# A change to a kernel

A Trainium2 kernel in raw Bass. Each change is traced through the code before it is run; then its result is given, and at the end why.

## The inputs

From the reference program:

~~~python
kernel_name = 'mk_metaformer_d2_conv_nhwc768_r4_6e9143'
~~~

The reference program's inputs, by name, type and shape:

~~~text
x: float32 [8, 16, 16, 192]
L0_conv_w_qkv: float32 [576, 192]
L0_conv_b_qkv: float32 [576]
L0_conv_w_proj: float32 [192, 192]
L0_conv_b_proj: float32 [192]
L0_ffn_Wg: float32 [32, 192]
L0_ffn_e_bias: float32 [32]
L0_ffn_W_gate_up: float32 [32, 192, 928]
L0_ffn_W_down: float32 [32, 464, 192]
L0_ffn_Wsg: float32 [192, 928]
L0_ffn_Wsu: float32 [192, 928]
L0_ffn_Wsd: float32 [928, 192]
L1_conv_Wq: float32 [192, 192]
L1_conv_bq: float32 [192]
L1_conv_Wk: float32 [192, 192]
L1_conv_bk: float32 [192]
L1_conv_Wv: float32 [192, 192]
L1_conv_bv: float32 [192]
L1_conv_Wo: float32 [192, 192]
L1_conv_bo: float32 [192]
L1_ffn_norm1_w: float32 [192]
L1_ffn_w_qkv: float32 [192, 288]
L1_ffn_w_out: float32 [192, 192]
L1_ffn_norm2_w: float32 [192]
L1_ffn_w_router: float32 [192, 16]
L1_ffn_w_gate_up: float32 [16, 192, 768]
L1_ffn_w_down: float32 [16, 384, 192]
~~~

## The kernel

This version passes the check below. Parts that the changes do not touch are left out, as marked.

~~~python
from contextlib import ExitStack
import numpy as np
import concourse.bass as bass
from concourse import mybir
P = 128
B, IMG, C = 8, 16, 192
NT = B * IMG * IMG // P
TOK = NT * P
NH, HD = 12, 16
WIN = 7
KC, KP, KH = 2, C // 2, C - P
E0, I0, IS0, TOP0, CAP = 32, 464, 928, 6, 48
SLOT = 64
NPAIR = E0 // 2
# ... lines 15 to 17 left out
E1, FF, NKV = 16, 384, 3
REP = NH // NKV
DC1 = FF // P
NSORT = 2 * TOK // P + E1
# ... lines 22 to 27 left out
WRING = 6
TURN = 12
# ... lines 30 to 33 left out
GUW1 = 3 * FF
# ... lines 35 to 55 left out
def constants():
# ... lines 57 to 88 left out
    for n, at in enumerate((token // IMG, token % IMG)):
        lies[:, :, n] = axis == at[:, :, None]
        first = start[at][:, :, None]
# ... lines 92 to 141 left out
def build(nc, d, out):
    ctx = ExitStack()
    with ctx:
# ... lines 145 to 150 left out
        def cst(name):
            at, n = CF[name]
            return cf[:, at:at + n]
# ... lines 154 to 156 left out
        ident = cst("ident")
# ... lines 158 to 171 left out
        R = sb("R", [P, RALL])
# ... lines 173 to 186 left out
        def half(k):
            return slice(k * KH, (k + 1) * KH)
# ... lines 189 to 246 left out
        ids_f = sb("ids_f", [P, NPAIR])
        ids_i = sb("ids_i", [P, NPAIR], I32)
# ... lines 249 to 253 left out
        hTs_words = sb("hTs_words", [P, 2 * 4 * P])
# ... lines 255 to 258 left out
        xf = xs_words[:, :].rearrange("p (r c) -> p r c", r=WRING)
# ... lines 260 to 267 left out
        xcT = R[:, at:at + KC * 2 * P].rearrange("p (k t) -> p k t", k=KC)[0:KP, :, :]
        at += KC * 2 * P
        mT = R[:, at:at + KC * 2 * P].rearrange("p (k t) -> p k t", k=KC)[0:KP, :, :]
        at += KC * 2 * P
# ... lines 272 to 274 left out
        w1_ring = [R[:, at + j * W1:at + (j + 1) * W1] for j in range(WRING)]
        at += WRING * W1
        y_back = R[:, at:at + 2 * NT * C].rearrange("p (k n c) -> p k n c", k=2, n=NT)
        assert at + 2 * NT * C <= RALL - 4 * FF
# ... lines 279 to 281 left out
        xsT = sb("xsT", [P, 2, KC, P])
        wslot = sb("wslot", [P, NPAIR, 2])
        wsl = sb("wsl", [P, NPAIR])
        y_f = sb("y_f", [P, 2, C])
        counts = sb("counts", [P, 6, E1])
        cmp = sb("cmp", [P, E1, 16])
        cmp2 = sb("cmp2", [P, NSORT, E1])
        cmp3 = sb("cmp3", [P, NSORT, E1])
# ... lines 290 to 293 left out
        tile_e = sb("tile_e", [P, NSORT])
        tile_ei = sb("tile_ei", [P, NSORT], I32)
        tile_b = sb("tile_b", [P, NSORT])
        tile_bi = sb("tile_bi", [P, NSORT], I32)
        empty = cmp2[:, :, :].rearrange("p a b -> p (a b)")[:, 0:ROW1]
        place_i = sb("place_i", [P, 2], I32)
        second = sb("second", [P, WRING])
        places = sb("places", [P, WRING])
# ... lines 302 to 307 stand in the diff
        PT, OB = [T0, T1], [O0, O1]
        LOGITS, RANKS = M1[:, 2 * C:2 * C + 2 * E1], M1[:, 2 * C + 2 * E1:2 * C + 4 * E1]
        TOTAL = M1[:, 2 * C + 4 * E1:2 * C + 5 * E1]
        def score_bank(a, u):
# ... lines 312 to 317 stand in the diff
        sorted_x = nc.dram_tensor("sorted_x", [(NBLOCK + 4) * P, ROW1], F32)
        token_y = nc.dram_tensor("token_y", [2 * TOK + 2 * P, C], F32)
        rows0_t = rows0[:, :].rearrange("(i t p) c -> i p t c", t=2, p=P)
        S = {}
        def s(name):
            if name not in S:
                S[name] = sem(name)
            return S[name]
# ... lines 326 to 341 left out
            eng.wait_ge(psem(name, a), count(a, name, i, k))
        for n in ("cf_loaded", "cb_loaded", "x0_loaded", "x1_loaded", "x_loaded", "wqkv_loaded", "wproj_loaded", "router_loaded",
                  "shared_loaded", "wsd_loaded", "wc_loaded",
# ... lines 345 to 355 stand in the diff
            s(f"b_rows{j}")
        for j in range(RING):
# ... lines 358 to 362 left out
        for j in range(WRING):
            s(f"w1_loaded{j}")
        for j in range(WRING):
# ... lines 366 to 409 left out
        def split_qk(a, i, link):
# ... lines 411 to 415 left out
            def part(side, at, n=1):
# ... lines 417 to 420 left out
            def first():
# ... lines 422 to 434 left out
            def places_k():
                nc.vector.tensor_copy(one(1, 2), one(1, 1))
                nc.vector.tensor_copy(part(1, 3, 2), part(1, 0).to_broadcast([P, nk, 2, HD])).then_inc(psem("parts"), 1)
# ... lines 438 to 598 left out
        def attention_act(act, a, i, before={}, last=lambda: None, turned=lambda: None):
            def gather_o(t):
                await_(act, a, "pv", i, NB * (t + 1))
                nc.scalar.activation(oT[:, t, :], OB[t][:, 0:NB * P], ACT.Copy).then_inc(psem("ot"), 1)
            for u in range(a.n + 2):
# ... lines 604 to 615 left out
                if u >= 2 and u % 2 == 1:
# ... lines 617 to 620 left out
                    copies_pt(lambda dst, src: nc.scalar.activation(dst, src, ACT.Copy), a, v).then_inc(psem("pta"), 1)
# ... lines 622 to 649 left out
        def transpose_pair(pe, src, bank=M0):
# ... lines 651 to 655 left out
        def copy_pair(dst, bank=M0):
# ... lines 657 to 695 left out
        def turns(eng, n, body, first=0):
            with eng.Fori(first, n - 1) as i:
                body(i, True)
            body(n - 1, False)
# ... lines 700 to 703 left out
        def two(psum_cols):
            return psum_cols.rearrange("p (t c) -> p t c", t=2)
# ... lines 706 to 725 left out
        def chunked(w):
            return w.rearrange("(p k) n -> p k n", k=KC)
        @block.sync
        def _(sp):
# ... lines 730 to 737 left out
            sp.dma_start(wg0[:, :, :], d["L0_ffn_Wg"].rearrange("p (k n) -> p k n", k=KC)).then_inc(s("router_loaded"), 16)
# ... lines 739 to 746 left out
            for j in range(2):
                load_gate_up(j)
                load_down(j)
# ... lines 750 to 756 stand in the diff
                sp.dma_start(rows0_t[bass.ds(i, 1), :, :, :].rearrange("a p t c -> (a p) t c"), row0)\
                    .then_inc(s("row_stored"), 16)
                sp.dma_start(sz[bass.ds(i, 1)].rearrange("a p n c -> (a p) n c"),
                             empty.unsqueeze(1).to_broadcast([P, E1 * REG // B, ROW1])).then_inc(s("zeroed"), 16)
# ... lines 761 to 765 left out
            for j0 in range(RING, NPAIR, 2):
                last = min(j0 + 2, NPAIR)
                for j in range(j0, last):
                    sp.wait_ge(s(f"b_gu{(j - RING) % 2}"), 2 * ((j - RING) // 2) + 2)
                    load_gate_up(j)
                for j in range(j0, last):
                    sp.wait_ge(s("b_y"), (j - RING) // 2 + 1)
# ... lines 773 to 775 left out
            def load_weights(t, j, ready=lambda: None):
                expert = sp.value_load(tile_ei[0:1, bass.ds(t, 1)], min_val=0, max_val=E1 - 1)
                ready()
                sp.dma_start(w1_ring[j], d["ffn1_w"][bass.ds(expert, 1)].rearrange("a p w -> (a p) w"))\
                    .then_inc(s(f"w1_loaded{j}"), 16)
            def load_rows(t, j, ready=lambda: None):
                block = sp.value_load(tile_bi[0:1, bass.ds(t, 1)], min_val=0, max_val=NBLOCK - 1)
                ready()
                sp.dma_start(xf[:, j, :], sx[bass.ds(block, 1)].rearrange("a p c -> (a p) c"))\
                    .then_inc(s(f"f_loaded{j}"), 16)
            sp.wait_ge(s("e_tiles"), 1)
            load_weights(0, 0)
            sp.wait_ge(s("scattered"), 64 * (B - 1))
            for t in (0, 1):
                load_rows(t, t)
            for t in (1, 2):
                load_weights(t, t)
            for t in (2, 3):
                load_rows(t, t)
            load_weights(3, 3)
            for t in (4, 5):
                load_rows(t, t)
# ... lines 798 to 821 stand in the diff
                sp.wait_ge(s(f"f_stored{r}"), 16 * (NSORT // 2))
            for b in range(BACK):
                n0, n1 = b * NT // BACK, (b + 1) * NT // BACK
# ... lines 825 to 827 left out
            for n in range(NT):
                sp.wait_ge(s("g_out"), n + 1)
                sp.dma_start(o[:, n, :], x_all[:, n, :]).then_inc(s("stored"), 16)
            sp.wait_ge(s("stored"), 16 * NT)
        @block.gpsimd
        def _(pool):
            def root(link, src, eps, dst=rstd):
                link(nc.gpsimd.tensor_tensor(dst[:, :], src, cst("neg")[:, eps:eps + 2], ALU.add))
                return nc.gpsimd.tensor_tensor(dst[:, :], dst[:, :], cst("neg")[:, 0:2], ALU.pow)
# ... lines 837 to 842 left out
            def a_body(i, more):
                link = Links(pool, s("a_pool"), i, 2)
                link.base = link.base + 1
                if more:
                    a_root(link, 2 * i + 2, EPS6)
                    a_root(link, 2 * i + 3, EPS5)
# ... lines 849 to 855 stand in the diff
                                        in_offset=bass.IndirectOffsetOnAxis(ids_i[:, j:j + 1], 0))\
                    .then_inc(s(f"b_rows{j // 2}"), 16)
            pool.wait_ge(s("a_done"), B + 1)
# ... lines 859 to 869 left out
            def c_onehot(i, t):
                for j in range(NPAIR):
                    ins = nc.gpsimd.tensor_scalar(comb_s[i % 2][:, t, j, :], cst("iota_tok"), ids_rel[:, j:j + 1], None,
# ... lines 873 to 875 left out
                link(nc.gpsimd.tensor_tensor(ids_rel[:, :], ids_rel[:, :], cst("back").to_broadcast([P, NPAIR]),
                                             ALU.add))
            def c_scatter(m):
                pool.wait_ge(s("c_slots"), m + 1)
                for k in range(2):
                    for t in range(2):
                        pool.indirect_dma_start(out=sorted_x[:, :],
                                                out_offset=bass.IndirectOffsetOnAxis(slots_i[:, k, t:t + 1], 0),
                                                in_=m_row[:, t, :], in_offset=None).then_inc(s("scattered"), 16)
            for t in range(2):
                c_onehot(0, t)
            pool.wait_ge(s("b_y"), 6)
# ... lines 888 to 891 left out
            pool.wait_ge(s("zeroed"), 16 * (B + 1))
# ... lines 893 to 909 left out
            def f_body(n, more):
                for r in range(2):
                    t = 2 * n + r
                    pool.wait_ge(s("f_yc"), t + 3)
                    nc.gpsimd.tensor_tensor(scratch[:, 25:26], cst("back"), cst("back"), ALU.add).then_inc(s("f_go"), 1)
                    pool.indirect_dma_start(out=token_y[:, :],
                                            out_offset=bass.IndirectOffsetOnAxis(place_i[:, r:r + 1], 0),
                                            in_=y_f[:, r, :], in_offset=None).then_inc(s(f"f_stored{r}"), 16)
                    pool.wait_ge(s("f_go"), t + 1)
# ... lines 919 to 923 left out
        def _(act):
# ... lines 925 to 929 left out
            def a_body(i, more):
                attention_act(act, NEIGH, i, last=lambda: a_head(i + 1, i + 2))
                act.wait_ge(s("a_tT"), i + 1)
                nc.scalar.activation(xnT_all[:, :, :], M0[:, :].rearrange("p (k t) -> p k t", k=KC), ACT.Copy)\
                    .then_inc(s("a_tTc"), 1)
                act.wait_ge(s("a_logits"), i + 1)
                nc.scalar.activation(expl[:, :, :], two(M1[:, 0:2 * E0]), ACT.Exp, scale=-1.0).then_inc(s("a_expl"), 1)
# ... lines 937 to 946 left out
            def b_rows(jj):
                act.wait_ge(s("b_xT"), jj + 1)
                nc.scalar.activation(xsT[:, :, :, :], M0[:, :].rearrange("p (r k t) -> p r k t", r=2, k=KC),
                                     ACT.Copy).then_inc(s("b_xTc"), 1)
            b_rows(0)
            def b_body(jj, more):
# ... lines 953 to 958 left out
                nc.scalar.activation(hTs[0:DP0, 0, :], PT[0][0:DP0, :], ACT.Copy).then_inc(s("b_hTc0"), 1)
            for jj in range(NPAIR // 2):
                b_body(jj, jj + 1 < NPAIR // 2)
            def w_head(m):
                act.wait_ge(s("w_xT"), m + 1)
                copy_pair(headT, M1 if m == 1 else S0).then_inc(s("w_xTc"), 1)
            def c_head(m):
                act.wait_ge(s("c_xT"), m + 1)
                copy_pair(xcT, M0 if m else O0).then_inc(s("c_xTc"), 1)
            def m_head(m):
                act.wait_ge(s("m_xT"), m + 1)
                copy_pair(mT, M1).then_inc(s("m_xTc"), 1)
# ... lines 971 to 976 left out
            def c_raw(m):
                for t in range(2):
                    await_(act, CAUSAL, "qkv", m, t + 1)
                    nc.scalar.activation(qkv_c[:, t, :], OB[t][:, 0:18 * HD], ACT.Copy).then_inc(s("c_raw"), 1)
# ... lines 981 to 1027 left out
            w_head(0)
            for i in range(-1, B):
                c_window(i)
# ... lines 1031 to 1041 stand in the diff
            for t in range(2):
                f_silu(t, t)
# ... lines 1044 to 1060 stand in the diff
                nc.vector.memset(v[:, :, :, 0:HD], 0.0)
                nc.vector.memset(v[:, :, :, HD:HD + 1], 1.0)
                nc.vector.memset(v[:, :, :, HD + 1:HV], 0.0)
# ... lines 1064 to 1072 left out
            ahead = [("a_done", 1), ("row_stored", 16), ("b_yc", 1), ("f_yc", 2)]
# ... lines 1074 to 1080 left out
            dve.wait_ge(s("x0_loaded"), 16)
            run(a_norm(link, 0, 1))
            dve.wait_ge(s("cb_loaded"), 16)
# ... lines 1084 to 1091 stand in the diff
            conv_v_dve(dve, NEIGH, brow, 0)
            for side in range(2):
# ... lines 1094 to 1100 stand in the diff
            dve.wait_ge(s("x1_loaded"), 16)
            def a_tail(link, i):
                dve.wait_ge(s("a_shared"), i + 1)
                link(nc.vector.tensor_tensor(image_x(i), image_x(i), two(M1[:, 0:2 * C]), ALU.add))
                dve.wait_ge(s("a_ids"), i + 1)
                link(nc.vector.tensor_tensor(ids_acc[:, :, :], ids_acc[:, :, :],
                                             M1[:, IDS:IDS + 3 * NPAIR].rearrange("p (j n) -> p j n", n=3), ALU.add))
                link(nc.vector.tensor_scalar(tokinfo[:, :, 0], tokinfo[:, :, 0], 2.0, None, ALU.add))
                nc.vector.memset(scratch[:, 15:16], 0.0).then_inc(s("a_done"), 1)
            def a_body(i, more, first=False):
                link = Links(dve, s("a_link"), i, LINKS["A"])
                link.base = link.base + (A_FIRST if first else A_FIRST - A_TAIL)
                between = {}
                if more:
# ... lines 1115 to 1119 left out
                if not first:
                    a_tail(link, i - 1)
                await_(dve, NEIGH, "proj", i, 1)
                link(nc.vector.tensor_tensor(image_x(i), image_x(i), two(T0[:, 0:2 * C]), ALU.add))
                ln_stats(link, i, s("a_var"))
                dve.wait_ge(s("a_rstd"), 2 * i + (3 if more else 2))
                dve.wait_ge(s("row_stored"), 16 * i + 16)
                ln_apply(row0, i).then_inc(s("a_tn"), 1)
                if more:
# ... lines 1129 to 1132 left out
                if first:
# ... lines 1134 to 1158 left out
                for g in range(GP):
# ... lines 1160 to 1162 left out
                    if g == 1:
                        dve.wait_ge(s("a_pos"), i + 1)
                        link(nc.vector.tensor_tensor(pos[:, :, :], two(M1[:, POS:POS + 2 * E0]), sig[:, :, :], ALU.add))
                    if g in (1, 2):
                        t = g - 1
                        nc.vector.tensor_tensor(onehot[t][:, :, 0:CAP],
                                                cst("iota_slot").unsqueeze(1).to_broadcast([P, E0, CAP]),
                                                pos[:, t, :].unsqueeze(2).to_broadcast([P, E0, CAP]), ALU.is_equal)\
                            .then_inc(s("a_onehot"), 1)
                if more:
# ... lines 1173 to 1175 left out
                if more and not first:
                    link.end()
            a_body(0, True, True)
            turns(dve, B, a_body, first=1)
            dve.wait_ge(s("a_ids"), B)
            nc.vector.tensor_tensor(ids_acc[:, :, :], ids_acc[:, :, :],
                                    M1[:, IDS:IDS + 3 * NPAIR].rearrange("p (j n) -> p j n", n=3), ALU.add)\
                .then_inc(s("b_link"), 1)
            dve.wait_ge(s("b_link"), 1)
            nc.vector.scalar_tensor_tensor(ids_f[:, :], ids_acc[:, :, 0], float(P), ids_acc[:, :, 1], ALU.mult, ALU.add)\
# ... lines 1186 to 1192 stand in the diff
            def slot_weights(j0, j1, n):
                for step, ins in enumerate((
                        lambda: nc.vector.tensor_tensor(wslot[:, j0:j1, :], pair_w(j0, j1),
                                                        cst("half").unsqueeze(1).to_broadcast([P, j1 - j0, 2]), ALU.mult),
                        lambda: nc.vector.tensor_tensor(wsl[:, j0:j1], wslot[:, j0:j1, 0], wslot[:, j0:j1, 1], ALU.add),
                        lambda: nc.vector.tensor_tensor(wsl[:, j0:j1], wsl[:, j0:j1], ids_acc[:, j0:j1, 2], ALU.mult))):
                    ins().then_inc(s("b_weights"), 1)
                    dve.wait_ge(s("b_weights"), 3 * n + step + 1)
            def b_body(jj, more):
                link = Links(dve, s("b_done"), jj, LINKS["B"])
# ... lines 1203 to 1208 left out
                nc.vector.tensor_copy(hTs[0:DP0, 1, :], PT[1][0:DP0, :]).then_inc(s("b_hTc1"), 1)
                dve.wait_ge(s("b_y"), jj + 1)
                link(nc.vector.tensor_tensor(y_f[:, :, :], two(M1[:, 0:2 * C]),
                                             wsl[:, bass.ds(2 * jj, 2)].unsqueeze(2).to_broadcast([P, 2, C]), ALU.mult))
                def part(k):
                    return y0_all[:, bass.ds(2 * jj, 2), k, :]
                nc.vector.memset(scratch[:, 14:15], 0.0).then_inc(s("b_yc"), 1)
                link(nc.vector.tensor_copy(part(0), y_f[:, :, :]))
                link(nc.vector.tensor_tensor(y_f[:, :, :], y_f[:, :, :], part(0), ALU.subtract))
                link(nc.vector.tensor_copy(part(1), y_f[:, :, :]))
                link(nc.vector.tensor_tensor(part(2), y_f[:, :, :], part(1), ALU.subtract))
                link.end()
            first_of = {0: (0, 2), 1: (2, HP), HP // 2: (HP, NPAIR)}
            for jj in range(NPAIR // 2):
                if jj in first_of:
                    j0, j1 = first_of[jj]
                    for n in range(j0 // 2, j1 // 2):
                        dve.wait_ge(s(f"b_rows{n}"), 32)
                    slot_weights(j0, j1, list(first_of).index(jj))
# ... lines 1228 to 1231 left out
            def combine(m):
                dve.wait_ge(s("c_comb"), 2 * m + 2)
                link(nc.vector.tensor_tensor(image_x(m), image_x(m), two((T1 if m == 1 else M1)[:, 0:2 * C]), ALU.add))
# ... lines 1235 to 1257 left out
            def m_rows(m):
                if m:
                    dve.wait_ge(s("scattered"), 64 * m)
                nc.vector.tensor_scalar(m_row[:, :, TOKC], m_row[:, :, TOKC], 2.0 * P, None, ALU.add)
                rms(1, "h", m, m_row, "c_mr")
            def rotate(m, t):
# ... lines 1264 to 1267 left out
                for wait, dst, tab in ((link.inc, rope_c, "cos"), (link, rope_s, "sin")):
                    wait(nc.vector.tensor_tensor(dst, raw, cst(tab)[:, t * HD:(t + 1) * HD].unsqueeze(1)
# ... lines 1270 to 1312 left out
            def weights(i):
                link(nc.vector.tensor_tensor(wsum[:, :, 0], top8[:, :, 0, 7], top8[:, :, 1, 7], ALU.add))
                link(nc.vector.reciprocal(wsum[:, :, 1], wsum[:, :, 0]))
                for k in range(2):
                    ins = nc.vector.tensor_tensor(w12_all[:, 2 * i:2 * i + 2, k], top8[:, :, 1 - k, 7],
                                                  wsum[:, :, 1], ALU.mult)
                ins.then_inc(s("c_done"), 1)
            def sorted_rows(i):
                def chosen(k):
                    return mask12_all[:, 2 * i:2 * i + 2, k, :]
                dve.wait_ge(s("c_rank"), i + 1)
                link(nc.vector.tensor_tensor(slot_g[:, :, :], two(RANKS),
                                             cst("regions").unsqueeze(1).to_broadcast([P, 2, E1]), ALU.add))
                link.inc(nc.vector.tensor_tensor(slot_m[:, 0, :, :], slot_g[:, :, :], chosen(1), ALU.mult))
                link.inc(nc.vector.tensor_tensor(slot_m[:, 1, :, :], slot_g[:, :, :], chosen(0), ALU.mult))
                link(nc.vector.tensor_tensor(slot_m[:, 2, :, :], chosen(1),
                                             cst("experts").unsqueeze(1).to_broadcast([P, 2, E1]), ALU.mult))
                link(nc.vector.tensor_reduce(slots[:, :, :], slot_m[:, :, :, :], AX, ALU.add))
                link.inc(nc.vector.tensor_copy(m_row[:, :, C:TOKC], m_row[:, :, P:C]))
                link.inc(nc.vector.tensor_copy(m_row[:, :, FIRST], slots[:, 2, :]))
                link(nc.vector.tensor_tensor(slots[:, 1, :], slots[:, 1, :], slots[:, 0, :], ALU.subtract))
                nc.vector.tensor_copy(slots_i[:, :, :], slots[:, 0:2, :]).then_inc(s("c_slots"), 1)
# ... lines 1335 to 1418 left out
            def elink(ins, wait=True):
                done[0] += 1
                ins.then_inc(s("e_link"), 1)
                if wait:
                    dve.wait_ge(s("e_link"), done[0])
# ... lines 1424 to 1437 left out
            def entered(t0, n):
                elink(nc.vector.tensor_reduce(tile_e[:, 0:n], cmp2[:, 0:n, :], AX, ALU.add))
                elink(nc.vector.tensor_scalar(tile_ei[:, t0:t0 + n], tile_e[:, 0:n], float(E1 - 1), None, ALU.min), False)
                nc.vector.memset(scratch[:, 9:10], 0.0).then_inc(s("e_tiles"), 1)
                elink(nc.vector.tensor_scalar(tile_n[:, t0:t0 + n], tile_e[:, 0:n], float(E1 - 1), 1.0, ALU.min, ALU.add))
            def first_full():
                dve.wait_ge(s("zeroed"), 16 * (B + 1))
# ... lines 1445 to 1449 left out
            def first_blocks():
                compared(EARLY)
                elink(nc.vector.tensor_tensor(tile_b[:, 0:EARLY], tile_b[:, 0:EARLY], cst("sorted")[:, 0:EARLY], ALU.add))
# ... lines 1453 to 1458 left out
            def rest_sums():
# ... lines 1460 to 1462 left out
            def rest_blocks():
                elink(nc.vector.tensor_tensor(counts[:, 2, :], counts[:, 2, :], early[:, 1:E1 + 1], ALU.subtract), False)
                elink(nc.vector.tensor_tensor(counts[:, 3, :], ahead_by[:, :], counts[:, 1, :], ALU.subtract))
                compared(NSORT - EARLY)
            def rest_done():
                n = NSORT - EARLY
                elink(nc.vector.tensor_tensor(tile_b[:, 0:n], tile_b[:, 0:n], cst("sorted")[:, 0:n], ALU.add))
                elink(nc.vector.tensor_scalar(tile_bi[:, EARLY:NSORT], tile_b[:, 0:n], early[:, 1:2], float(NBLOCK - 1),
# ... lines 1471 to 1486 left out
                c_causal(i)
            def f_place(t, j, k):
# ... lines 1489 to 1496 stand in the diff
                dve.wait_ge(s("f_silu"), t + 1)
                nc.vector.tensor_tensor(h1[:, j % 4, :], h1[:, j % 4, :], GU[j % 2][1][:, 0:FF], ALU.mult)\
                    .then_inc(s("f_h"), 1)
            causal_sums(B - 1)
            for t in range(2):
                f_place(t, t, 0)
            m_rows(B - 1)
            for t in range(2):
                f_mult(t, t)
            for t in range(2, 4):
                f_place(t, t, 0)
            highest_logit(B - 1)
            probabilities(B - 1)
            highest()
            strike()
# ... lines 1512 to 1537 stand in the diff
                n0, n1 = b * NT // BACK, (b + 1) * NT // BACK
                for k in range(2):
                    for n in range(n0, n1):
                        ins = nc.vector.scalar_tensor_tensor(x_all[:, n, :], y_back[:, k, n, :], w12_all[:, n, k:k + 1],
                                                             x_all[:, n, :], ALU.mult, ALU.add)
                        ins.then_inc(s("g_out" if k else "g_link"), 1)
                    if k == 0:
                        dve.wait_ge(s("g_link"), n1)
        @block.tensor
        def _(pe):
# ... lines 1548 to 1550 left out
                pe.wait_ge(s("a_xn"), i + 1)
                transpose_pair(pe, xn, S0).then_inc(s("a_xT"), 1)
            a_head(0)
# ... lines 1554 to 1560 stand in the diff
            project(pe, NEIGH, wproj, 0)
            pe.wait_ge(s("router_loaded"), 16 * 2)
            pe.wait_ge(s("shared_loaded"), 16)
            pe.wait_ge(s("wsd_loaded"), 16)
            def a_body(i, more):
                if more:
# ... lines 1567 to 1571 left out
                ins.then_inc(s("a_tT"), 1)
                if more:
                    conv_v_pe(pe, NEIGH, headT, wqkv, i + 1)
                pe.wait_ge(s("a_done"), i + 1)
                pe.wait_ge(s("a_tTc"), i + 1)
                for t in range(2):
                    for k in range(KC):
                        rows = rows_of(k, 0)
                        ins = nc.tensor.matmul(M1[:, t * E0:(t + 1) * E0], xnT_all[rows, k, t * P:(t + 1) * P],
                                               wg0[rows, k, :], start=(k == 0), stop=(k == KC - 1))
                ins.then_inc(s("a_logits"), 1)
                def gates(g):
                    for k in range(KC):
                        for c in range(2):
                            for part in range(2):
                                rows, at = rows_of(k, part), (2 * g + c) * DP0
                                ins = nc.tensor.matmul(GATE[g % 3][part][0:DP0, c * 256:(c + 1) * 256],
                                                       wsgu[rows, 2 if k else part, at:at + DP0], xnT_all[rows, k, :],
                                                       start=(k == 0 and c == 0), stop=(k == 1 and c == 1))
                    ins.then_inc(s("a_gu"), 1)
                def positions():
                    pe.wait_ge(s("a_mask"), i + 1)
                    tri, ones = cstb("tri"), cstb("ones")
                    at = M1[:, POS:POS + E0]
                    nc.tensor.matmul(at, tri, mask_b[:, 0, :], start=True, stop=False)
                    nc.tensor.matmul(at, ones, before0[:, :], start=False, stop=True)
                    at = M1[:, POS + E0:POS + 2 * E0]
# ... lines 1599 to 1601 left out
                def slot_ids(j0, j1):
# ... lines 1603 to 1651 left out
            def b_rows(jj):
                pe.wait_ge(s(f"b_rows{jj}"), 32)
                if jj:
                    pe.wait_ge(s("b_xTc"), jj)
                for r in range(2):
                    ins = transpose_rows(slot_row(2 * jj + r)[:, 0:C], r * 256, r * 256 + P)
                ins.then_inc(s("b_xT"), 1)
            def b_gate_up(jj):
                for r in range(2):
# ... lines 1661 to 1663 left out
                    if r == 0:
                        pe.wait_ge(s("b_xTc"), jj + 1)
# ... lines 1666 to 1680 left out
            def b_body(jj, more):
# ... lines 1682 to 1689 left out
                pe.wait_ge(s("b_yc"), jj + 1)
# ... lines 1691 to 1701 left out
                ins.then_inc(s("b_y"), 1)
# ... lines 1703 to 1706 left out
            pe.wait_ge(s("b_done"), LINKS["B"] * (NPAIR // 2))
# ... lines 1708 to 1725 left out
            def m_head(m):
                pe.wait_ge(s("c_mr"), m + 1)
                if m + 3 < B:
                    pe.wait_ge(s("w_var"), m + 4)
                transpose_pair(pe, m_row, M1).then_inc(s("m_xT"), 1)
# ... lines 1731 to 1740 left out
            def logits(m):
                pe.wait_ge(s("m_xTc"), m + 1)
                for t in range(2):
                    for k in range(KC):
                        ins = nc.tensor.matmul(LOGITS[:, t * E1:(t + 1) * E1], mT[:, k, t * P:(t + 1) * P],
                                               wr1[:, k, :], start=(k == 0), stop=(k == KC - 1))
                ins.then_inc(s("c_logits"), 1)
            def ranks(m):
                pe.wait_ge(s("c_masks"), m + 1)
                if m + 2 >= B:
                    nc.tensor.matmul(TOTAL, cstb("ones"), before_all[:, 2 * m + 2, :], start=True, stop=True)
                for t in range(2):
                    rank = RANKS[:, t * E1:(t + 1) * E1]
                    nc.tensor.matmul(rank, cstb("tri"), mask12_all[:, 2 * m + t, 0, :], start=True, stop=False)
                    ins = nc.tensor.matmul(rank, cstb("ones"), before_all[:, 2 * m + t, :], start=False, stop=True)
                ins.then_inc(s("c_rank"), 1)
# ... lines 1757 to 1804 left out
            def c_causal(i):
# ... lines 1806 to 1816 left out
                if i + 1 == B:
                    extra[0] = lambda: ranks(i - 1)
                elif i >= 1:
                    extra[1] = lambda: logits(i - 1)
                    extra[(10, "transposed")] = lambda: ranks(i - 1)
# ... lines 1822 to 1830 left out
            c_comb(1, 0, NPAIR, T1)
            w_head(0)
            c_comb(1, NPAIR, NPAIR + 4, T1)
# ... lines 1834 to 1836 left out
            c_comb(1, NPAIR + 4, 2 * NPAIR, T1)
            transpose_qk(pe, WINDOW, 0)
            w_head(1, M1)
# ... lines 1840 to 1898 stand in the diff
          "shared_dn": (P, SC * C), "ffn0_gu": (NPAIR, P, GUW0), "ffn0_dn": (NPAIR, P, DNW0),
          "L1_conv_w": (C, 3 * C), "L1_conv_Wo": (C, C), "brow1": (P, 4 * C), "L1_ffn_w_qkv": (C, 18 * HD),
# ... lines 1901 to 1911 left out
def kernel(**inputs):
# ... lines 1913 to 1927 left out
    ffn1_w = np.concatenate([gu[:, :P, :], np.concatenate([gu[:, P:, :FF], gu[:, P:, FF:]], 1),
                             dn.reshape(E1, DC1, P, C).transpose(0, 2, 1, 3).reshape(E1, P, DC1 * C)], 2)
# ... lines 1930 to 1953 left out
~~~

## The check

Each version is built for the chip and then run in the instruction-level simulator with its race detector on. The run must end, and the outputs must be finite and agree with the reference within bounds. A version can fail by a data race, a semaphore race, a deadlock, NaN or inf, wrong values, a read of memory that it has not written, or a refusal by the build. The simulator fills memory that was never written with NaN and refuses most reads of bytes that still belong to an earlier tile.

## Change 1, to the kernel above

~~~diff
--- before.py
+++ after.py
@@ -302,6 +302,7 @@
         tile_n = sb("tile_n", [P, NSORT])
         early = sb("early", [P, E1 + 2])
         ahead_by = sb("ahead_by", [P, E1])
+        h1T = hTs_words[:, 0:2 * FF].rearrange("p (r f) -> p r f", r=2)
         h1 = R[:, RALL - 4 * FF:RALL].rearrange("p (r f) -> p r f", r=4)
         BK = [ctx.enter_context(nc.psum_tensor(f"bank{j}", [P, 512], F32)) for j in range(8)]
         S0, S1, T0, T1, O0, O1, M0, M1 = BK
@@ -312,6 +313,7 @@
             return ((M0, S0, S1) if a is CAUSAL else (S0, S1, M0))[u % 3]
         POS, IDS = 2 * C, 2 * C + 2 * E0
         GU = [(S0, S1), (O0, O1)]
+        XT, HT, Y = T0[:, 0:2 * P], T1[:, 0:FF], M0[:, 0:C]
         GATE = [(T0, T1), (O0, O1), (S0, S1)]
         GP = SC // 2
         rows0 = nc.dram_tensor("rows0", [TOK, C + E0], F32)
@@ -345,11 +347,11 @@
                   "wf_loaded", "row_stored", "set",
                   "a_var", "a_rstd", "a_xn", "a_tn", "a_xT", "a_xTc", "a_logits", "a_expl", "a_mask", "a_pos",
                   "a_onehot", "a_ids", "a_gu", "a_silu", "a_h", "a_shared", "a_row", "a_link", "a_pool", "a_done",
-                  "b_idf", "b_weights", "b_link", "b_done",
+                  "b_weights", "b_link", "b_done",
                   "c_onehot", "c_comb", "c_link", "c_var", "c_u", "c_ss", "c_rstd", "c_xn", "c_xT", "c_xTc",
-                  "c_mr", "a_tT", "a_tTc", "b_xT", "b_xTc", "b_y", "b_yc", "f_xT", "f_xTc", "f_y", "f_yc", "f_gu", "f_silu", "f_h", "f_link", "f_stored0", "f_stored1",
+                  "c_mr", "a_tT", "a_tTc", "b_xT", "b_xTc", "b_y", "b_yc", "f_xT", "f_xTc", "f_y", "f_yc", "f_gu", "f_silu", "f_h", "f_hT", "f_hTc", "f_stored0", "f_stored1",
                   "c_logits", "c_negmax", "c_expl", "c_pool", "c_masks", "c_rank", "c_slots", "c_done", "w_var", "w_rstd", "w_xn", "w_xT", "w_xTc", "c_raw", "m_xT", "m_xTc",
-                  "e_link", "e_tiles", "scattered", "zeroed", "f_place", "f_go", "e_empty", "g_link", "g_out", "stored",
+                  "e_link", "e_tiles", "scattered", "zeroed", "f_place", "f_go", "g_link", "g_out", "stored",
                   "back0", "back1", "back2", "back3"):
             s(n)
         for j in range(NPAIR // 2):
@@ -750,7 +752,7 @@
             for dst, src in ((wqkvf, chunked(d["L1_ffn_w_qkv"])), (wof, chunked(d["L1_ffn_w_out"])),
                              (norm_w, d["norm_w"]), (wr1, chunked(d["L1_ffn_w_router"]))):
                 sp.dma_start(dst[:, :, :], src).then_inc(s("wf_loaded"), 16)
-            sp.wait_ge(s("set"), 1)
+            sp.wait_ge(s("set"), 2)
             sp.dma_start(sx[NBLOCK - 1], empty).then_inc(s("zeroed"), 16)
             with sp.Fori(0, B) as i:
                 sp.wait_ge(s("a_row"), i + 1)
@@ -798,24 +800,24 @@
             for t in (4, 5):
                 load_weights(t, t)
             def rows_ahead(t, j):
-                load_rows(t + WRING, j, lambda: (sp.wait_ge(s("f_xT"), t + 1), sp.wait_ge(s("f_place"), t + 1)))
-            for t in range(WRING):
+                load_rows(t + WRING, j, lambda: (sp.wait_ge(s("f_xT"), t + 1), sp.wait_ge(s("f_place"), 2 * t + 2)))
+            for t in range(4):
                 rows_ahead(t, t)
             for t in range(WRING):
+                if t + 4 < WRING:
+                    rows_ahead(t + 4, t + 4)
                 load_weights(t + WRING, t, lambda: sp.wait_ge(s("f_y"), t + 1))
             sp.wait_ge(s("e_tiles"), 2)
             sp.wait_ge(s("scattered"), 64 * B)
             for t in range(EARLY - WRING, WRING + 4):
                 rows_ahead(t, t % WRING)
             def f_body(n, more, j0=0):
-                for j in range(j0, TURN, 2):
-                    for r in range(2):
-                        if more or j + r + 4 + WRING < TURN:
-                            rows_ahead(n * TURN + j + r + 4, (j + r + 4) % WRING)
-                    for r in range(2):
-                        t = n * TURN + j + r
-                        if more or j + r + WRING < TURN:
-                            load_weights(t + WRING, (j + r) % WRING, lambda: sp.wait_ge(s("f_y"), t + 1))
+                for j in range(j0, TURN):
+                    t = n * TURN + j
+                    if more or j + 4 + WRING < TURN:
+                        rows_ahead(t + 4, (j + 4) % WRING)
+                    if more or j + WRING < TURN:
+                        load_weights(t + WRING, j % WRING, lambda: sp.wait_ge(s("f_y"), t + 1))
             f_body(0, True, WRING)
             turns(sp, NSORT // TURN, f_body, first=1)
             for r in range(2):
@@ -849,7 +851,7 @@
                 else:
                     a_root(link, 2 * i + 2, EPS5)
             turns(pool, B, a_body)
-            pool.wait_ge(s("b_idf"), 1)
+            pool.wait_ge(s("b_link"), 3)
             pool.wait_ge(s("row_stored"), 16 * B + 16)
             for j in range(NPAIR):
                 pool.indirect_dma_start(out=slot_row(j), out_offset=None, in_=rows0[:, :],
@@ -1031,11 +1033,16 @@
                 c_causal(i)
             def f_rows(t, j):
                 act.wait_ge(s("f_xT"), t + 1)
-                nc.scalar.activation(xsT[:, j % 2, :, :], PT[j % 2][:, 0:2 * P].rearrange("p (k t) -> p k t", k=KC),
+                nc.scalar.activation(xsT[:, j % 2, :, :], XT.rearrange("p (k t) -> p k t", k=KC),
                                      ACT.Copy).then_inc(s("f_xTc"), 1)
             def f_silu(t, j):
                 act.wait_ge(s("f_gu"), t + 1)
                 nc.scalar.activation(h1[:, j % 4, :], GU[j % 2][0][:, 0:FF], ACT.Silu).then_inc(s("f_silu"), 1)
+            def f_turned(t, j, first=False):
+                act.wait_ge(s("f_hT"), t + 1)
+                if not first:
+                    act.wait_ge(s("f_y"), t - 1)
+                nc.scalar.activation(h1T[:, j % 2, :], HT, ACT.Copy).then_inc(s("f_hTc"), 1)
             for t in range(2):
                 f_rows(t, t)
             squares("h", B - 1)
@@ -1044,17 +1051,19 @@
             for t in range(2, 4):
                 f_rows(t, t)
             m_head(B - 1)
+            f_turned(0, 0, True)
             router(B - 1)
-            def f_body(n, more):
-                for j in range(0, TURN, 2):
+            def f_body(n, more, first=False):
+                for j in range(TURN):
                     t = n * TURN + j
-                    for r in (2, 3):
-                        if more or j + r < TURN:
-                            f_silu(t + r, j + r)
-                    for r in (4, 5):
-                        if more or j + r < TURN:
-                            f_rows(t + r, j + r)
-            turns(act, NSORT // TURN, f_body)
+                    if more or j + 2 < TURN:
+                        f_silu(t + 2, j + 2)
+                    if more or j + 1 < TURN:
+                        f_turned(t + 1, j + 1, first and j == 0)
+                    if more or j + 4 < TURN:
+                        f_rows(t + 4, j + 4)
+            f_body(0, True, True)
+            turns(act, NSORT // TURN, f_body, first=1)
         @block.vector
         def _(dve):
             for v in (v_sb, v_causal):
@@ -1084,8 +1093,8 @@
             nc.vector.tensor_copy(cb[:, :], y0_words[:, 0:NCB])
             nc.vector.tensor_copy(tokinfo[:, :, :], y0_words[:, CB["tokinfo"][0]:NCB].rearrange("p (t n) -> p t n", t=2))
             nc.vector.tensor_scalar(m_row[:, :, TOKC], cst("place")[:, 0:2], -2.0 * P, None, ALU.add)
-            nc.vector.memset(empty, 0.0).then_inc(s("e_empty"), 1)
-            dve.wait_ge(s("e_empty"), 1)
+            nc.vector.memset(empty, 0.0).then_inc(s("set"), 1)
+            dve.wait_ge(s("set"), 1)
             nc.vector.tensor_copy(empty[:, TOKC:TOKC + 1], cst("place")[:, NT + 1:NT + 2]).then_inc(s("set"), 1)
             dve.wait_ge(s("wqkv_loaded"), 32)
             conv_qk_dve(dve, NEIGH, brow, 0)
@@ -1094,7 +1103,7 @@
                 sight(side, NEIGH)
             run(split_qk(NEIGH, 0, link))
             link.end()
-            dve.wait_ge(s("set"), 1)
+            dve.wait_ge(s("set"), 2)
             nc.vector.memset(onehot[0][:, :, :], 0.0)
             nc.vector.memset(onehot[1][:, :, :], 0.0)
             run(qk_copies_dve(dve, NEIGH, 0))
@@ -1186,7 +1195,7 @@
                 .then_inc(s("b_link"), 1)
             dve.wait_ge(s("b_link"), 2)
             nc.vector.tensor_copy(ids_rel[:, :], ids_f[:, :])
-            nc.vector.tensor_copy(ids_i[:, :], ids_f[:, :]).then_inc(s("b_idf"), 1)
+            nc.vector.tensor_copy(ids_i[:, :], ids_f[:, :]).then_inc(s("b_link"), 1)
             dve.wait_ge(s("a_shared"), B)
             nc.vector.tensor_tensor(x_all[:, 2 * B - 2:2 * B, :], x_all[:, 2 * B - 2:2 * B, :], two(M0[:, 0:2 * C]), ALU.add)\
                 .then_inc(s("a_done"), 1)
@@ -1489,8 +1498,8 @@
                 x, at = xf[:, j % WRING, :], slice(j % WRING, j % WRING + 1)
                 dve.wait_ge(s(f"f_loaded{j % WRING}"), 16 * k + 16)
                 nc.vector.tensor_tensor(second[:, at], x[:, FIRST:FIRST + 1], tile_n[:, bass.ds(t, 1)], ALU.not_equal)\
-                    .then_inc(s("f_link"), 1)
-                dve.wait_ge(s("f_link"), t + 1)
+                    .then_inc(s("f_place"), 1)
+                dve.wait_ge(s("f_place"), 2 * t + 1)
                 nc.vector.scalar_tensor_tensor(places[:, at], second[:, at], float(TOK), x[:, TOKC:TOKC + 1],
                                                ALU.mult, ALU.add).then_inc(s("f_place"), 1)
             def f_mult(t, j):
@@ -1512,26 +1521,24 @@
             masks(B - 1)
             earlier(B - 1)
             def f_body(n, more, first=False, mixed={}, after={}):
-                for j in range(0, TURN, 2):
+                for j in range(TURN):
                     t = n * TURN + j
-                    for r in (2, 3):
-                        if more or j + r < TURN:
-                            f_mult(t + r, j + r)
+                    r = j % 2
+                    if more or j + 2 < TURN:
+                        f_mult(t + 2, j + 2)
                     run(mixed.get(j, []))
-                    for r in (4, 5):
-                        if more or j + r < TURN:
-                            f_place(t + r, j + r, n * (TURN // WRING) + (j + r) // WRING)
-                    for r in range(2):
-                        if not first or j:
-                            dve.wait_ge(s(f"f_stored{r}"), 16 * (n * (TURN // 2) + j // 2))
-                        dve.wait_ge(s("f_place"), t + r + 1)
-                        nc.vector.tensor_tensor(place_i[:, r:r + 1], places[:, (j + r) % WRING:(j + r) % WRING + 1],
-                                                cst("limit")[:, r:r + 1], ALU.min)
-                    dve.wait_ge(s("f_y"), t + 2)
-                    nc.vector.tensor_copy(y_f[:, :, :], two(M0[:, 0:2 * C])).then_inc(s("f_yc"), 2)
+                    if more or j + 4 < TURN:
+                        f_place(t + 4, j + 4, n * (TURN // WRING) + (j + 4) // WRING)
+                    if not first or j >= 2:
+                        dve.wait_ge(s(f"f_stored{r}"), 16 * (n * (TURN // 2) + j // 2))
+                    dve.wait_ge(s("f_place"), 2 * t + 2)
+                    nc.vector.tensor_tensor(place_i[:, r:r + 1], places[:, j % WRING:j % WRING + 1],
+                                            cst("limit")[:, r:r + 1], ALU.min)
+                    dve.wait_ge(s("f_y"), t + 1)
+                    nc.vector.tensor_copy(y_f[:, r, :], Y).then_inc(s("f_yc"), 1)
                     run(after.get(j, []))
-            f_body(0, True, True, {0: [lambda: weights(B - 1), lambda: sorted_rows(B - 1)]},
-                   {0: [rest_sums], 2: [rest_blocks], 4: [rest_done]})
+            f_body(0, True, True, {1: [lambda: weights(B - 1), lambda: sorted_rows(B - 1)]},
+                   {1: [rest_sums], 3: [rest_blocks], 5: [rest_done]})
             turns(dve, NSORT // TURN, f_body, first=1)
             for b in range(BACK):
                 dve.wait_ge(s(f"back{b}"), 32)
@@ -1554,7 +1561,7 @@
             pe.wait_ge(s("a_xTc"), 1)
             conv_qk_pe(pe, NEIGH, headT, wqkv, 0)
             conv_v_pe(pe, NEIGH, headT, wqkv, 0)
-            pe.wait_ge(s("set"), 1)
+            pe.wait_ge(s("set"), 2)
             transpose_qk(pe, NEIGH, 0)
             attention_pe(pe, NEIGH, 0, {(NEIGH.n, "transposed"): lambda: a_head(1)})
             pe.wait_ge(s("wproj_loaded"), 16)
@@ -1840,59 +1847,65 @@
             for i in range(-1, B):
                 c_window(i)
                 c_causal(i)
-            def f_xT(t, j, k):
+            def f_xT(t, j, k, first=False):
                 pe.wait_ge(s(f"f_loaded{j % WRING}"), 16 * k + 16)
+                if not first:
+                    pe.wait_ge(s("f_xTc"), t)
                 for part in range(2):
-                    ins = nc.tensor.transpose(PT[j % 2][:, part * P:(part + 1) * P],
+                    ins = nc.tensor.transpose(XT[:, part * P:(part + 1) * P],
                                               xf[:, j % WRING, part * P:(part + 1) * P], ident)
                 ins.then_inc(s("f_xT"), 1)
             def f_gate_up(t, j, n):
-                for r in range(2):
-                    pe.wait_ge(s(f"w1_loaded{(j + r) % WRING}"), 16 * (n * (TURN // WRING) + (j + r) // WRING) + 16)
-                    w = w1_ring[(j + r) % WRING]
-                    for part in range(2):
-                        for c in range(DC1):
-                            nc.tensor.matmul(GU[r][part][:, c * P:(c + 1) * P],
-                                             w[:, part * FF + c * P:part * FF + (c + 1) * P],
-                                             xsT[:, r, 0, :], start=(c == 0), stop=False)
-                for r in range(2):
-                    w = w1_ring[(j + r) % WRING]
-                    for c in range(DC1):
-                        for part in range(2):
-                            ins = nc.tensor.matmul(GU[r][part][:, c * P:(c + 1) * P],
-                                                   w[half(part), 2 * FF + c * P:2 * FF + (c + 1) * P],
-                                                   xsT[half(part), r, 1, :], start=False, stop=(c == DC1 - 1))
-                    ins.then_inc(s("f_gu"), 1)
+                r = j % 2
+                pe.wait_ge(s(f"w1_loaded{j % WRING}"), 16 * (n * (TURN // WRING) + j // WRING) + 16)
+                pe.wait_ge(s("f_xTc"), t + 1)
+                w = w1_ring[j % WRING]
+                for part in range(2):
+                    nc.tensor.matmul(GU[r][part][:, 0:FF], xsT[:, r, 0, :], w[:, part * FF:(part + 1) * FF],
+                                     start=True, stop=False)
+                for part in range(2):
+                    ins = nc.tensor.matmul(GU[r][part][:, 0:FF], xsT[half(part), r, 1, :], w[half(part), 2 * FF:3 * FF],
+                                           start=False, stop=True)
+                ins.then_inc(s("f_gu"), 1)
+            def f_hT(t, j, first=False):
+                pe.wait_ge(s("f_h"), t + 1)
+                if not first:
+                    pe.wait_ge(s("f_hTc"), t)
+                for c in range(DC1):
+                    ins = nc.tensor.transpose(HT[:, c * P:(c + 1) * P], h1[:, j % 4, c * P:(c + 1) * P], ident)
+                ins.then_inc(s("f_hT"), 1)
             def f_down(t, j):
-                for r in range(2):
-                    w = w1_ring[(j + r) % WRING]
-                    for c in range(DC1):
-                        ins = nc.tensor.matmul(M0[:, r * C:(r + 1) * C], h1[:, (j + r) % 4, c * P:(c + 1) * P],
-                                               w[:, GUW1 + c * C:GUW1 + (c + 1) * C], start=(c == 0), stop=(c == DC1 - 1))
-                    ins.then_inc(s("f_y"), 1)
+                r = j % 2
+                pe.wait_ge(s("f_yc"), t + 2)
+                pe.wait_ge(s("f_hTc"), t + 1)
+                w = w1_ring[j % WRING]
+                for c in range(DC1):
+                    ins = nc.tensor.matmul(Y, h1T[:, r, c * P:(c + 1) * P],
+                                           w[:, GUW1 + c * C:GUW1 + (c + 1) * C], start=(c == 0), stop=(c == DC1 - 1))
+                ins.then_inc(s("f_y"), 1)
             for t in range(2):
-                f_xT(t, t, 0)
-            pe.wait_ge(s("f_xTc"), 2)
-            f_gate_up(0, 0, 0)
+                f_xT(t, t, 0, t == 0)
+            for t in range(2):
+                f_gate_up(t, t, 0)
             for t in range(2, 4):
                 f_xT(t, t, 0)
             m_head(B - 1)
             pe.wait_ge(s("c_u"), nth_square("h", B - 1))
+            f_hT(0, 0, True)
             def f_body(n, more, mixed={}, behind={}):
-                for j in range(0, TURN, 2):
+                for j in range(TURN):
                     t = n * TURN + j
-                    pe.wait_ge(s("f_h"), t + 2)
                     run(mixed.get(j, []))
                     if more or j + 2 < TURN:
-                        pe.wait_ge(s("f_xTc"), t + 4)
+                        pe.wait_ge(s("f_h"), t + 1)
                         f_gate_up(t + 2, j + 2, n)
-                    for r in (4, 5):
-                        if more or j + r < TURN:
-                            f_xT(t + r, j + r, n * (TURN // WRING) + (j + r) // WRING)
+                    if more or j + 1 < TURN:
+                        f_hT(t + 1, j + 1)
+                    if more or j + 4 < TURN:
+                        f_xT(t + 4, j + 4, n * (TURN // WRING) + (j + 4) // WRING)
                     run(behind.get(j, []))
-                    pe.wait_ge(s("f_yc"), t + 2)
                     f_down(t, j)
-            f_body(0, True, {0: [lambda: logits(B - 1)]}, {0: [lambda: ranks(B - 1)]})
+            f_body(0, True, {0: [lambda: logits(B - 1)]}, {1: [lambda: ranks(B - 1)]})
             turns(pe, NSORT // TURN, f_body, first=1)
 SHAPES = {"x": (TOK, C), "cf": (P, NCF), "cb": (P, NCB), "L0_conv_w_qkv": (C, 3 * C), "L0_conv_w_proj": (C, C),
           "brow0": (P, 4 * C), "L0_ffn_Wg": (P, 2 * E0), "ebias": (P, E0), "shared_gu": (P, 3 * IS0),
~~~

### Trace

1. Hunks in order.
- Names: `h1T`, 768 columns of `hTs_words`; `XT` in T0, `HT` in T1, `Y` in M0.
- Semaphores: `b_idf`, `f_link`, `e_empty` go; `f_hT`, `f_hTc` come.
- SP: `set` threshold 2; `rows_ahead` waits `f_place` 2t+2; prologue and body go one tile at a time.
- Pool: `b_link` 3 replaces `b_idf` 1.
- ACT: `f_rows` reads XT; new `f_turned`; body per tile, first turn peeled.
- DVE: `empty` increments `set` twice; `ids_i` increments `b_link`; `f_place` increments twice; body per tile; mixed/after keys move to 1, 1/3/5.
- PE: `set` 2; single-bank `f_xT`; `f_gate_up` operands swapped; new `f_hT`; `f_down` reads `h1T`; ranks move to j=1.

2. Shapes. `h1T` takes 768 of the 1024 words of `hTs_words`, as [P,2,384]. XT is 1024 bytes, HT 1536, Y 768, each within a 2 KiB bank. GU banks S0,S1,O0,O1, plus T0,T1,M0, and M1 for router work, are disjoint.

3. Does the swapped product keep its meaning? `xsT[:, r, 0, :]` is [channel, token] and `w[:, part*FF:(part+1)*FF]` is [channel, ff]; lhsT.T @ rhs gives [token, ff], N=384. The tail pairs `xsT[half(part), r, 1, :]` with `w[half(part), 2*FF:3*FF]`. `m_row[:, :, C:TOKC]` copies P:C, so partitions 64..127 of chunk 1 repeat channels 128..191, and `ffn1_w` stacks gate rows over up rows. Both halves match. Each bank gets one start=True over all 384 columns, then one start=False with stop=True. The two tail matmuls sit on different row halves but write different banks.

4. `f_hT` transposes h1[token, c*P:(c+1)*P] into HT[ff, token] through fp32 `ident`; `f_turned` copies it; `f_down` uses `h1T[:, r, c*P..]` as [ff, token] against [ff, C]. The output is [token, C], as before. Three transposes into one bank accumulate nothing, so clearing of bits is harmless. ACT writes SBUF, so no narrow PSUM write arises.

5. XT has one buffer. `f_xT(t)` waits `f_xTc` >= t, the copy of t-1: t=1 waits 1, t=4 waits 4, t=47 waits 47. xsT slot: could `f_rows(t+4)` overwrite what `f_gate_up(t+2)` reads? PE issues `f_gate_up(t+2)` before `f_xT(t+4)`, ACT waits `f_xT` t+5, and the Trainium skill's TensorE page has matmuls completing in program order. In the prologue both gate_ups precede `f_xT(2)`. Closed.

6. GU: `f_gate_up(t+2)` comes after `f_h` >= t+1, so mult(t), and silu(t) before it, are done. The first gate_up now waits `f_xTc` 1 rather than 2. Does that lose an order? ACT's `f_rows(0)` already follows all earlier ACT work, and `f_rows(1)` adds no DVE dependency. No order on S or O banks is lost.

7. h1, ring of 4: `f_silu(t+2)` replaces tile t-2. It waits `f_gu` t+3, whose matmul follows `f_hT(t-2)` on PE. h1T, ring of 2: `f_turned(t)` waits `f_y` >= t-1, meaning `f_down(t-2)` finished; tiles 0 and 1 skip it rightly. HT: `f_hT(t)` waits `f_hTc` >= t. Each copy is read only after `f_hTc` t+1.

8. Y and y_f. `f_yc` starts at 2 through `ahead`. `f_down(0)` waits 2, `f_down(1)` waits 3, which is the copy of tile 0. Pool waits t+3 for tile t. DVE before tile 2 waits `f_stored0` 16; tile 3 waits `f_stored1` 16; tile 12 (n=1, j=0) waits `f_stored0` 96, six scatters of even tiles. `place_i` is written just before the `y_f` copy that increments; VectorE is FIFO, so pool's wait on the copy covers it. Only one scatter per parity is in flight.

9. `f_place`: tile t gives 2t+1 and 2t+2, both from DVE. The intermediate wait is 2t+1 and readers use 2t+2. Could `second` of a later tile satisfy 2t+2 early? It would be 2t+3, behind places(t) on the same FIFO. `f_place` is called in order 0,1,2,... Closed.

10. SP. Prologue `rows_ahead(0..3)` loads 6..9; then t=0 loads rows 10 and weights 6; t=1 rows 11 and weights 7; t=2..5 weights 8..11. Next rows 12..15 with `range(EARLY - WRING, WRING + 4)`, consistent with EARLY=12 (its definition is left out). The body from j=6 loads rows 16 and weights 12. Last turn: rows for j<2, weights for j<6, ending at tile 47. Ring counters agree.

11. Progress, start. PE: xT0, xT1 (needs ACT rows0), gate_up 0 and 1, xT2, xT3 (needs ACT rows2). ACT reaches rows2 after rows0, rows1, `squares` and silu0/1, which need DVE `causal_sums` and the two gate_ups, not `m_head`. PE then does `m_head`, `f_hT(0)` on `f_h` 1. ACT does `m_head`, `f_turned(0)`, then router, so `f_hTc` 1 does not depend on router. PE body 0: logits, gate_up(2), hT(1), xT(4), down(0). All are met without DVE's body.

12. Does moving ranks to j=1 close a cycle? DVE j=0 does mult(2), place(4), then needs `f_y` 1, already given. DVE j=1 does mult(3), needing `f_gu` 4 from PE's gate_up(3), issued before ranks; hT(2) needs `f_h` 3 from DVE j=0. Then `c_rank` arrives, `c_slots` follows, pool can scatter. The first `f_stored` wait is at j=2, after that. `e_tiles` 2 comes after DVE j=5, needing only tiles below 12; SP waits there after `f_y` 6, and PE first needs row 12 at j=8. `f_place(12)` also falls at j=8, after `rest_done`. No cycle.

13. A middle turn: PE at t needs rows(t+2), mult(t+1), turned(t), rows(t+3), copy(t-1), all from other engines' iteration t-1 or earlier. ACT's turned(t+1) needs hT(t+1) and down(t-1). Last turn, j=11: only down on PE, no silu, turned or rows on ACT; counts match.

14. `set`: memset gives 1, TOKC copy 2; SP, PE and DVE printed waits are 2. `b_link`: 1, 2, then `ids_i` 3; `ids_rel` precedes it on DVE, and pool waits 3.

15. T1 is first written by `f_hT(0)`, after `pe.wait_ge(s("c_u"), ...)` and later than the old code's second transpose. Whether another view of `hTs_words` is live late, or a hidden waiter still uses `set` 1, is in left-out lines.

16. Weighing: no printed line leads to a fault. The riskiest new access is ACT's overwrite of `h1T`, closed by `act.wait_ge(s("f_y"), t - 1)`. The forecast is a pass, with unseen aliases of `hTs_words` as the remaining doubt.

Verdict before the run: it passes the check (chance of passing: 86 in 100).

### Result

The version passed the check. It also gave the right result on a Trainium2 chip.

## Why change 1 passed

A near version failed with a data race:

~~~text
PsumBankConflict: PSUM bank conflict (core 0): Activation READ(bank2) and the earlier PE WRITE(bank2) both use PSUM bank 2, partitions 0-31, and nothing orders them: the earlier instruction is PE instruction #5981 and engine Activation is only synchronized with PE instructions through #5979.
Prior Instruction I-12670 :  PE Matmult out=[dt.float32@bank2_set+384:[[512, 128], [1, 128]]] in=[dt.float32@cf_set:[[877, 128], [1, 128]], dt.float32@xs_words_set+386:[[1548, 128], [1, 128]]] start_tensor_calc=True stop_tensor_calc=True is_transpose=True tile_size=(128, 128) tile_position=(0, 0)  update:S[f_xT]++1
[cut]
~~~

From that version to this one (the hunks that bear on the fault; 3 others are left out):

~~~diff
--- before.py
+++ after.py
@@ -314,6 +314,5 @@
         POS, IDS = 2 * C, 2 * C + 2 * E0
         GU = [(S0, S1), (O0, O1)]
-        XT = [T0[:, 0:2 * P], T0[:, 2 * P:4 * P]]
-        HT = [T1[:, 0:FF], M1[:, 0:FF]]
+        XT, HT, Y = T0[:, 0:2 * P], T1[:, 0:FF], M0[:, 0:C]
         GATE = [(T0, T1), (O0, O1), (S0, S1)]
         GP = SC // 2
@@ -1035,5 +1034,5 @@
             def f_rows(t, j):
                 act.wait_ge(s("f_xT"), t + 1)
-                nc.scalar.activation(xsT[:, j % 2, :, :], XT[j % 2].rearrange("p (k t) -> p k t", k=KC),
+                nc.scalar.activation(xsT[:, j % 2, :, :], XT.rearrange("p (k t) -> p k t", k=KC),
                                      ACT.Copy).then_inc(s("f_xTc"), 1)
             def f_silu(t, j):
@@ -1849,8 +1848,10 @@
                 c_window(i)
                 c_causal(i)
-            def f_xT(t, j, k):
+            def f_xT(t, j, k, first=False):
                 pe.wait_ge(s(f"f_loaded{j % WRING}"), 16 * k + 16)
+                if not first:
+                    pe.wait_ge(s("f_xTc"), t)
                 for part in range(2):
-                    ins = nc.tensor.transpose(XT[j % 2][:, part * P:(part + 1) * P],
+                    ins = nc.tensor.transpose(XT[:, part * P:(part + 1) * P],
                                               xf[:, j % WRING, part * P:(part + 1) * P], ident)
                 ins.then_inc(s("f_xT"), 1)
@@ -1867,20 +1868,22 @@
                                            start=False, stop=True)
                 ins.then_inc(s("f_gu"), 1)
-            def f_hT(t, j):
+            def f_hT(t, j, first=False):
                 pe.wait_ge(s("f_h"), t + 1)
+                if not first:
+                    pe.wait_ge(s("f_hTc"), t)
                 for c in range(DC1):
-                    ins = nc.tensor.transpose(HT[j % 2][:, c * P:(c + 1) * P], h1[:, j % 4, c * P:(c + 1) * P], ident)
+                    ins = nc.tensor.transpose(HT[:, c * P:(c + 1) * P], h1[:, j % 4, c * P:(c + 1) * P], ident)
                 ins.then_inc(s("f_hT"), 1)
             def f_down(t, j):
                 r = j % 2
-                pe.wait_ge(s("f_yc"), t + 1)
+                pe.wait_ge(s("f_yc"), t + 2)
                 pe.wait_ge(s("f_hTc"), t + 1)
                 w = w1_ring[j % WRING]
                 for c in range(DC1):
-                    ins = nc.tensor.matmul(M0[:, r * C:(r + 1) * C], h1T[:, r, c * P:(c + 1) * P],
+                    ins = nc.tensor.matmul(Y, h1T[:, r, c * P:(c + 1) * P],
                                            w[:, GUW1 + c * C:GUW1 + (c + 1) * C], start=(c == 0), stop=(c == DC1 - 1))
                 ins.then_inc(s("f_y"), 1)
             for t in range(2):
-                f_xT(t, t, 0)
+                f_xT(t, t, 0, t == 0)
             for t in range(2):
                 f_gate_up(t, t, 0)
~~~

The likeliest place to break was one engine reading a PSUM bank while PE writes it. The Trainium skill's PSUM page states the rule: two engines must be kept apart by bank and quadrant, disjoint columns included.

The near version split T0 into halves, `XT = [T0[:, 0:2 * P], T0[:, 2 * P:4 * P]]`, and `f_xT` waited only on `f_loaded`. The message names PE #5981 writing `bank2` at column 384 from `xs_words_set+386`. With a row of 258 words, 258 + 128 = 386, so this is the second transpose of ring slot 1, likely tile 1. ACT was ordered only through #5979, so the reader is likely `f_rows(0)`, reading the other half. The message does not name that instruction.

Here XT is one buffer, and `pe.wait_ge(s("f_xTc"), t)` holds `f_xT(t)` until tile t-1 has been copied: tile 1 waits 1, tile 47 waits 47. ACT's `f_xT` wait of t+1 orders the other direction.

The same rule is met in T1 by `pe.wait_ge(s("f_hTc"), t)`. In M0 it is met by `pe.wait_ge(s("f_yc"), t + 2)`, which, with `f_yc` starting at 2, waits for the copy of tile t-1. The near version's looser `f_yc` wait of t+1 was not reported on.

The trace in hindsight. The forecast was right. Step 5 decided it, with "`f_xT(t)` waits `f_xTc` >= t", and steps 7 and 8 closed T1 and M0 the same way. Step 14 is false: "SP, PE and DVE printed waits are 2". DVE also has a printed `dve.wait_ge(s("set"), 1)` between the memset and the TOKC copy; its later wait is 2. The final risk named was `h1T`, an SBUF buffer, while the near run broke on a shared bank. Step 10's EARLY=12, step 11's `squares` needs and step 15's aliases of `hTs_words` rested on left-out lines; the pass shows no fault there in the simulator, and the chip run gave the right result.

To carry over. When a pipeline loop goes from pairs to single tiles and its PSUM buffers are regrouped, check for each bank that the next PE write waits for the previous tile's read by the other engine. Disjoint column halves of one bank do not remove that need.
